# A change to a kernel

A Trainium2 kernel in raw Bass. Each change is traced through the code before it is run; then its result is given, and at the end why.

## The inputs

From the reference program:

~~~python
kernel_name = 'mk_gnn_preln_d1_gnn_r8_a14c38'
_drawn_inputs = setup_inputs
def setup_inputs(seed: int=0):
    np.random.seed(seed)
    _w = jnp.asarray
    def _rec_inputs():
        import jax
        import jax.numpy as jnp
        _gk = jax.random.key(seed)
        x = -0.000202 + 1 * jax.random.normal(jax.random.fold_in(_gk, 1), (6250, 128), jnp.float32)
        _s = jax.random.randint(jax.random.fold_in(_gk, 2), (50000,), 0, 6250, jnp.int32)
        _d = jax.random.randint(jax.random.fold_in(_gk, 3), (50000,), 0, 6250, jnp.int32)
        _loop = jnp.arange(6250, dtype=jnp.int32)
        src = jnp.concatenate([_s, _d, _loop])
        dst = jnp.concatenate([_d, _s, _loop])
        _o = jnp.argsort(dst, stable=True)
        src = src[_o]
        dst = dst[_o]
        edge_attr_128 = -8.16379e-05 + 0.999858 * jax.random.normal(jax.random.fold_in(_gk, 12), (106250, 128), jnp.float32)
        return (x, src, dst, edge_attr_128)
    x, src, dst, edge_attr_128 = _rec_inputs()
    def _L0_gnn_setup():
        import jax, jax.numpy as jnp
        import numpy as np
        N_NODES = 6250
        N_EDGES = 100000
        F_X = 128
        F_E = 128
        HIDDEN = 512
        F_OUT = 128
        key = jax.random.key(seed)
        k1, k2, k3, k4, k5, k6 = jax.random.split(key, 6)
        nodes = jax.random.normal(k1, (N_NODES, F_X), dtype=jnp.float32)
        edge_attr = jax.random.normal(k2, (N_EDGES, F_E), dtype=jnp.float32)
        senders = jax.random.randint(k3, (N_EDGES,), 0, N_NODES, dtype=jnp.int32)
        receivers = jax.random.randint(k4, (N_EDGES,), 0, N_NODES, dtype=jnp.int32)
        W1 = jax.random.normal(k5, (F_E + F_X, HIDDEN), dtype=jnp.float32) * (1.0 / np.sqrt(F_E + F_X))
        b1 = jnp.zeros((HIDDEN,), dtype=jnp.float32)
        W2 = jax.random.normal(k6, (HIDDEN, F_OUT), dtype=jnp.float32) * (1.0 / np.sqrt(HIDDEN))
        b2 = jnp.zeros((F_OUT,), dtype=jnp.float32)
        return {'nodes': nodes, 'edge_attr': edge_attr, 'senders': senders, 'receivers': receivers, 'W1': W1, 'b1': b1, 'W2': W2, 'b2': b2}
    _L0_gnn_all = _L0_gnn_setup()
    _L0_gnn_in = {k: v for k, v in _L0_gnn_all.items() if k in ('W1', 'b1', 'W2', 'b2')}
    del _L0_gnn_all
    return {'x': x, 'src': src, 'dst': dst, 'edge_attr_128': edge_attr_128, 'L0_gnn_W1': _L0_gnn_in['W1'], 'L0_gnn_b1': _L0_gnn_in['b1'], 'L0_gnn_W2': _L0_gnn_in['W2'], 'L0_gnn_b2': _L0_gnn_in['b2']}
def setup_inputs(seed=0):
    import zlib
    import numpy as np
    out = dict(_drawn_inputs(seed))
    spreads = {'L0_gnn_b1': (0.0, 0.1), 'L0_gnn_b2': (0.0, 0.1)}
    factors = {}
    for name, (base, spread) in spreads.items():
        noise = np.random.default_rng([zlib.crc32(name.encode()), seed]).standard_normal(out[name].shape)
        drawn = base * np.exp(spread * noise) if base else spread * noise
        out[name] = jnp.asarray(drawn.astype(out[name].dtype))
    for name, factor in factors.items():
        out[name] = (out[name] * factor).astype(out[name].dtype)
    return out
~~~

## The kernel

This version passes the check below. Parts that the changes do not touch are left out, as marked.

~~~python
from contextlib import ExitStack
import concourse.bass as bass
from concourse import mybir
P = 128
F32 = mybir.dt.float32
F32R = mybir.dt.float32r
I32 = mybir.dt.int32
ALU = mybir.AluOpType
ACT = mybir.ActivationFunctionType
AX_X = mybir.AxisListType.X
G = 3
CHUNK = P * G
W = 32
TILES = 4
ROUND = TILES * CHUNK
RING = 8
HOTS = 8
BLOCK = 2 * P
SLACK = 3 * CHUNK
WIDE = 512
CLEARS = 8
def graph_layer(nc, x, dst, edge_attr, W1, b1, W2, b2, out):
    N, F = x.shape
    E = edge_attr.shape[0]
    H = W1.shape[1]
    HT = H // P
    MEAN = E // N
    FULL = E // CHUNK
    REST = E - FULL * CHUNK
    GR = 7
    KREST = REST // GR
    NR = FULL // TILES
    NROUNDS = NR + 1
    NB = -(-N // BLOCK)
    NLAST = N - (NB - 1) * BLOCK
    NWIDE = -(-(N + W) // WIDE)
    CC = FULL - 2 * P
# ... lines 38 to 45 left out
    for b in range(NB - 1):
        assert ROUND * rounds_by(b) - SLACK >= MEAN * BLOCK * (b + 1) or rounds_by(b) == NROUNDS
    ROUNDS = [list(range(rounds_by(b - 1) if b else 0, rounds_by(b))) for b in range(NB)]
    assert max(len(r) for r in ROUNDS) <= 4
    def chunks_of(r):
        return [FULL] if r == NR else list(range(r * TILES, (r + 1) * TILES))
    def chunks_by(b):
# ... lines 53 to 69 stand in the diff
            return ctx.enter_context(nc.sbuf_tensor(name, shape, dt))
        def sem(name):
            return ctx.enter_context(nc.semaphore(name))
        edges = sb("edges", [P, RING, TILES * G * F])
        aggT = sb("aggT", [P, NWIDE * WIDE])
        hT_hi = sb("hT_hi", [P, N], F32R)
        hT_lo = sb("hT_lo", [P, N], F32R)
        xs = sb("xs", [P, NB, 2 * F])
        onehot = sb("onehot", [P, HOTS, TILES * G, W])
        relA = sb("relA", [P, CHUNK])
        relB = sb("relB", [P, CHUNK])
# ... lines 81 to 84 left out
        colA = sb("colA", [P, 8])
        colB = sb("colB", [P, 8])
        colC = sb("colC", [CC, 8])
        colD = sb("colD", [1, 8])
        limit = sb("limit", [P, 3])
        base_tab = sb("base_tab", [1, NROUNDS * TILES], I32)
# ... lines 91 to 93 left out
        ident = sb("ident", [P, P])
        sums = sb("sums", [P, 2, 4 * F])
        w1 = sb("w1", [P, 2, H])
# ... lines 97 to 100 left out
        w2 = sb("w2", [P, HT, F])
        b1_row = sb("b1_row", [HT, P])
        b1_col = sb("b1_col", [P, HT])
# ... lines 104 to 113 left out
        outrow = sb("outrow", [P, 2, 2 * F])
        early = hidden[:, :, :].rearrange("p t n -> p (t n)").bitcast(I32)
        dstA = early[:, 0:CHUNK]
        dstB = early[:, CHUNK:2 * CHUNK]
        dstC = early[0:CC, 2 * CHUNK:3 * CHUNK]
        dstD = early[0:1, 3 * CHUNK:3 * CHUNK + REST]
# ... lines 120 to 124 left out
        bank = [ctx.enter_context(nc.psum_tensor(f"bank{i}", [P, 512], F32)) for i in range(8)]
# ... lines 126 to 128 left out
        hid_ps = [bank[3], bank[4], bank[6], bank[7]]
        out_ps = bank[5]
        row_ps = bank[5]
# ... lines 132 to 137 stand in the diff
        b2_landed = sem("b2_landed")
        w1_landed = sem("w1_landed")
        w2_landed = sem("w2_landed")
        edges_landed = [sem(f"edges_landed{i}") for i in range(RING)]
# ... lines 142 to 146 left out
        agg_cleared = sem("agg_cleared")
        rel_ready = sem("rel_ready")
        rel_turned = sem("rel_turned")
        rel_copied = sem("rel_copied")
        bases_turned = sem("bases_turned")
        bases_ready = sem("bases_ready")
        overrun_ready = sem("overrun_ready")
        overrun_turned = sem("overrun_turned")
# ... lines 155 to 167 left out
        b1_ready = sem("b1_ready")
# ... lines 169 to 175 left out
        hidden_summed = sem("hidden_summed")
        hidden_ready = sem("hidden_ready")
# ... lines 178 to 183 stand in the diff
        wide_turned = sem("wide_turned")
        wide_copied = sem("wide_copied")
# ... lines 186 to 190 left out
        rounds_v = edge_attr[0:FULL * CHUNK, :].rearrange("(r t p g) f -> p r t (g f)", p=P, g=G, t=TILES)
        chunks_v = edge_attr[0:FULL * CHUNK, :].rearrange("(c p g) f -> p c (g f)", p=P, g=G)
        rest_v = edge_attr[FULL * CHUNK:E, :].rearrange("(p g) f -> p (g f)", g=GR)
        x_v = x[0:(NB - 1) * BLOCK, :].rearrange("(b p j) f -> p b (j f)", p=P, j=2)
        x_last_v = x[(NB - 1) * BLOCK:N, :].rearrange("(p j) f -> p (j f)", j=2)
        out_v = out[0:(NB - 1) * BLOCK, :].rearrange("(b p j) f -> p b (j f)", p=P, j=2)
# ... lines 197 to 199 left out
        def _(sp):
            def load(r):
                if r >= RING:
                    sp.wait_ge(round_summed, r - RING + 1)
                slot = r % RING
                if r == NR:
                    sp.dma_start(edges[0:KREST, slot, 0:GR * F], rest_v).then_inc(edges_landed[slot], 16)
                else:
                    sp.dma_start(edges[:, slot, :].rearrange("p (t n) -> p t n", t=TILES),
                                 rounds_v[:, r, :, :]).then_inc(edges_landed[slot], 16)
            def load_x(b):
                if b - 3 >= 4:
                    sp.wait_ge(x_landed[b % 4], 16 * ((b - 3) // 4))
                sp.dma_start(xs[:, b, :], x_v[:, b, :]).then_inc(x_landed[b % 4], 16)
            def store(n, s):
                sp.wait_ge(out_added, n + 1)
                bs = blocks_of(s)
# ... lines 217 to 244 stand in the diff
                with sp.Fori(0, FULL) as c:
                    sp.wait_ge(wide_summed, c * NWIDE + 1)
# ... lines 247 to 257 stand in the diff
                w, par = width(b), b % 2
                pool.wait_ge(stats_ready, b + 1)
                if b >= 2:
                    pool.wait_ge(xn_ready, b - 1)
                nc.gpsimd.tensor_scalar(var[0:w, par, :], meanvar[0:w, par, :, 1], 1e-5, None,
                                        ALU.add).then_inc(var_ready, 1)
# ... lines 264 to 270 left out
            nc.gpsimd.memset(ident[:, :], 0.0).then_inc(const_step, 1)
            nc.gpsimd.iota(iota_i[:, 0:WIDE], [[1, WIDE]], base=0, channel_multiplier=0).then_inc(iota_i_ready, 1)
            for i in range(3):
                nc.gpsimd.iota(limit_i[:, i:i + 1], [[0, 1]], base=i * P * CHUNK - SLACK,
                               channel_multiplier=CHUNK).then_inc(const_step, 1)
            nc.gpsimd.memset(power[:, :], -0.5).then_inc(const_step, 1)
            pool.wait_ge(const_step, 5)
            nc.gpsimd.affine_select(out=ident[:, :], in_=ident[:, :], compare_op=ALU.not_equal, fill=1.0,
# ... lines 279 to 298 stand in the diff
                if b >= 2:
                    act.wait_ge(h_turned, b - 1)
                for j in range(2):
                    ins = nc.scalar.activation(xn[0:w, par, j, :], xs[0:w, b, j * F:(j + 1) * F], ACT.Relu,
                                               bias=shift[0:w, par, j:j + 1], scale=rstd[0:w, par, j:j + 1])
                ins.then_inc(xn_ready, 1)
            def h_out(b):
                w = width(b)
                act.wait_ge(h_turned, b + 1)
                nc.scalar.activation(hT_hi[:, b * BLOCK:b * BLOCK + 2 * w], tr_ps[:, 0:2 * w],
                                     ACT.Copy).then_inc(hT_hi_ready, 1)
            def copy_sums(k):
                act.wait_ge(round_summed, rounds_by(k))
                if k >= 2:
                    act.wait_ge(sums_turned, k - 1)
                rows, n = (W, F) if k == NB - 1 else (P, len(ROUNDS[k]) * F)
                nc.scalar.activation(sums[0:rows, k % 2, 0:n], sums_ps[0:rows, 0:n], ACT.Copy).then_inc(sums_copied, 1)
            def round_agg(b, added, halves, n):
                act.wait_ge(agg_added, added)
                if not (isinstance(n, int) and n == 0):
                    act.wait_ge(hidden_summed, n * HT)
                nc.scalar.activation(agg_hi[:, halves].rearrange("f (j p) -> f j p", j=2),
                                     aggT[:, bass.ds(b * BLOCK, halves.stop - halves.start)
                                          ].rearrange("f (p j) -> f j p", j=2), ACT.Copy).then_inc(agg_hi_ready, 1)
            def relu(n, s):
                cols = cols_of(s)
                for t in range(HT):
                    act.wait_ge(hidden_summed, n * HT + t + 1)
                    if t == 0 and not (isinstance(n, int) and n == 0):
                        act.wait_ge(out_summed, n)
                    nc.scalar.activation(hidden[:, t, 0:cols], hid_ps[t][:, 0:cols], ACT.Relu,
# ... lines 330 to 353 stand in the diff
            again = act.value_load(flag[0:1, 0:1], min_val=0, max_val=1)
# ... lines 355 to 366 stand in the diff
        def _(dve):
            links = [0]
            def link(ins):
                links[0] += 1
                ins.then_inc(vec_step, 1)
                dve.wait_ge(vec_step, links[0])
            def build(r):
# ... lines 374 to 382 left out
                nc.vector.tensor_tensor(hot, of.unsqueeze(2).to_broadcast([p, n, W]),
                                        iota[0:p, 0:W].unsqueeze(1).to_broadcast([p, n, W]),
# ... lines 385 to 392 stand in the diff
                    dve.wait_ge(x_landed[b % 4], 16 * ((b - 3) // 4 + 1))
                for j in range(2):
                    nc.vector.bn_stats(halves[0:w, par, j, :], xs[0:w, b, j * F:(j + 1) * F]).then_inc(halves_ready, 1)
# ... lines 396 to 398 left out
                for j in range(2):
                    ins = nc.vector.bn_aggr(meanvar[0:w, par, j, :], halves[0:w, par, j, :])
                ins.then_inc(stats_ready, 1)
            def add_b2(b):
                w = width(b)
                dve.wait_ge(xn_ready, b + 1)
                if b == 0:
                    dve.wait_ge(b2_landed, 16)
                r = xs[0:w, b, :].rearrange("p (j f) -> p j f", j=2)
                nc.vector.tensor_tensor(r, r, b2_all[0:w, :].unsqueeze(1).to_broadcast([w, 2, F]),
                                        ALU.add).then_inc(residual_ready, 1)
            def rest_of_h(b):
                w = width(b)
                dve.wait_ge(hT_hi_ready, b + 1)
                cols = slice(b * BLOCK, b * BLOCK + 2 * w)
                nc.vector.tensor_tensor(hT_lo[:, cols], tr_ps[:, 0:2 * w], hT_hi[:, cols].bitcast(F32),
                                        ALU.subtract).then_inc(hT_lo_ready, 1)
            def rest_of_agg(n, b, halves):
                dve.wait_ge(agg_hi_ready, n + 1)
                split = lambda t: t.rearrange("f (j p) -> f j p", j=2)
                nc.vector.tensor_tensor(split(agg_lo[:, halves]),
                                        aggT[:, bass.ds(b * BLOCK, halves.stop - halves.start)
                                             ].rearrange("f (p j) -> f j p", j=2),
                                        split(agg_hi[:, halves].bitcast(F32)), ALU.subtract).then_inc(agg_lo_ready, 1)
            def finish(n, s):
                bs = blocks_of(s)
# ... lines 425 to 442 stand in the diff
                _, bases = nc.values_load_multi_w_load_instructions(
                    base_tab[0:1, first:last], engines=[dve.engine], min_val=0, max_val=N - 1,
                    skip_runtime_bounds_check_because="clamped when written")
                return bases
            def add_sums(k, bases):
                first, last = (chunks_by(k - 1) if k else 0), chunks_by(k)
                dve.wait_ge(sums_turned, k + 1)
                if k:
                    dve.wait_ge(agg_added, first)
                order = list(range(first, last, 2)) + list(range(first + 1, last, 2))
                for n, c in enumerate(order):
                    if c == first + 1:
                        dve.wait_ge(agg_added, first + n)
# ... lines 456 to 462 left out
            def turned_ab(i, done, first=0, last=P):
                nc.vector.tensor_copy(
                    relT[:, i * P + first:i * P + last, :].rearrange("p c g -> p g c"),
                    hid_ps[i][:, 0:G * P].rearrange("p (g c) -> p g c", c=P)[:, :, first:last]).then_inc(done, 1)
            def turned_cd(done):
                nc.vector.tensor_copy(relT[:, 2 * P:FULL, :].rearrange("p c g -> p g c"),
                                      misc_ps[:, 0:G * CC].rearrange("p (g c) -> p g c", c=CC)).then_inc(done, 1)
                nc.vector.tensor_copy(relT_rest[0:KREST, :], misc_ps[0:KREST, 64:64 + GR]).then_inc(done, 1)
            def overrun(col, rel, lim):
                link(nc.vector.tensor_reduce(col[:, 1:2], rel[:, :], AX_X, ALU.max))
                link(nc.vector.tensor_reduce(col[:, 2:3], rel[:, :], AX_X, ALU.min))
                if lim is None:
                    link(nc.vector.tensor_scalar(col[:, 3:4], col[:, 0:1], float(-MEAN), float(FULL * CHUNK - SLACK),
                                                 ALU.mult, ALU.add))
                else:
                    link(nc.vector.scalar_tensor_tensor(col[:, 3:4], col[:, 0:1], float(-MEAN), lim, ALU.mult, ALU.add))
                link(nc.vector.scalar_tensor_tensor(col[:, 4:5], col[:, 2:3], -1.0, col[:, 3:4], ALU.mult, ALU.max))
# ... lines 480 to 486 stand in the diff
            dve.wait_ge(iota_ready, 1)
            for r in ROUNDS[0]:
                build(r)
            turned_ab(0, rel_copied, 4 * TILES, P)
# ... lines 491 to 543 stand in the diff
                    link(nc.vector.tensor_copy(over[:, 1:2], colD[:, 5:6]))
                    dve.wait_ge(over_read, 1)
# ... lines 546 to 555 stand in the diff
            with dve.If(again > 0):
                dve.wait_ge(round_summed, NROUNDS)
                for col, rel in ((colA, relA), (colB, relB), (colC, relC), (colD, relD)):
                    nc.vector.tensor_scalar(rel[:, :], rel[:, :], col[:, 0:1], None, ALU.add).then_inc(wide_rel_ready, 1)
                for j in range(NWIDE):
                    nc.vector.memset(wide_base[:, j:j + 1], float(j * WIDE)).then_inc(wide_rel_ready, 1)
                dve.wait_ge(agg_hi_ready, NB)
                nc.vector.memset(aggT[:, :], 0.0).then_inc(wide_added, 1)
# ... lines 564 to 569 left out
                def wide(c, of, p, g):
                    with dve.Fori(0, NWIDE) as j:
# ... lines 572 to 582 left out
                        win = aggT[:, bass.ds(j * WIDE, WIDE)]
                        nc.vector.tensor_tensor(win, sums_ps[:, :], win, ALU.add).then_inc(wide_added, 1)
                with dve.Fori(0, FULL) as c:
                    wide(c, relT[:, bass.ds(c, 1), :].rearrange("p c g -> p (c g)"), P, G)
                wide(FULL, relT_rest[0:KREST, :], KREST, GR)
                def again_group(n, s):
# ... lines 589 to 596 stand in the diff
        def _(pe):
            def turn_ab(i, rel):
                for g in range(G):
                    ins = nc.tensor.transpose(hid_ps[i][:, g * P:(g + 1) * P], rel[:, g:CHUNK:G], ident[:, :])
                return ins
            def turn_cd():
                for g in range(G):
                    nc.tensor.transpose(misc_ps[:, g * CC:(g + 1) * CC], relC[:, g:CHUNK:G], ident[0:CC, 0:CC])
# ... lines 605 to 618 stand in the diff
                    pe.wait_ge(onehot_ready, r + 1)
                    if r == NR:
                        for g in range(GR):
                            ins = nc.tensor.matmul(sums_ps[0:W, cols], onehot[0:KREST, hots, g, :],
                                                   edges[0:KREST, slot, g * F:(g + 1) * F], start=(g == 0),
                                                   stop=(g == GR - 1))
                    else:
                        for g in range(G):
                            for t in range(TILES):
                                e = t * G + g
                                ins = nc.tensor.matmul(sums_ps[t * W:(t + 1) * W, cols], onehot[:, hots, e, :],
                                                       edges[:, slot, e * F:(e + 1) * F], start=(g == 0),
                                                       stop=(g == G - 1))
                    ins.then_inc(round_summed, 1)
            def turn_sums(k):
                pe.wait_ge(sums_copied, k + 1)
                if k >= 1:
                    pe.wait_ge(agg_added, chunks_by(k - 1))
                rows = W if k == NB - 1 else P
                for i in range(len(ROUNDS[k])):
                    ins = nc.tensor.transpose(turn_ps[:, i * F:i * F + rows], sums[0:rows, k % 2, i * F:(i + 1) * F],
                                              ident[0:rows, 0:rows])
                ins.then_inc(sums_turned, 1)
            def turn_x(b):
                w, par = width(b), b % 2
                pe.wait_ge(xn_ready, b + 1)
                if b >= 1:
                    pe.wait_ge(hT_lo_ready, b)
                for j in range(2):
                    ins = nc.tensor.transpose(tr_ps[:, j * w:(j + 1) * w], xn[0:w, par, j, :], ident[0:w, 0:w])
                ins.then_inc(h_turned, 1)
# ... lines 650 to 661 left out
            def layer1_agg(n, s, done):
                cols = cols_of(s)
                pe.wait_ge(agg_lo_ready, done)
                for t in range(HT):
                    to = slice(t * P, (t + 1) * P)
                    products = ((w1_hi, agg_hi), (w1_hi, agg_lo), (w1_lo, agg_hi))
                    for i, (wt, v) in enumerate(products):
                        ins = nc.tensor.matmul(hid_ps[t][:, 0:cols], wt[:, 0, to], v[:, 0:cols], start=False, stop=(i == 2))
                    ins.then_inc(hidden_summed, 1)
            def layer2(n, s):
                if not (isinstance(n, int) and n == 0):
                    pe.wait_ge(out_added, n)
                pe.wait_ge(hidden_ready, n * HT + HT)
                at = 0
                for i, b in enumerate(blocks_of(s)):
                    w = width(b)
                    for j in range(2):
                        for t in range(HT):
                            ins = nc.tensor.matmul(out_ps[0:w, (2 * i + j) * F:(2 * i + j + 1) * F],
                                                   hidden[:, t, at:at + w], w2[:, t, :], start=(t == 0), stop=(t == HT - 1))
                        at += w
                ins.then_inc(out_summed, 1)
# ... lines 684 to 722 stand in the diff
            pe.wait_ge(flag_ready, 1)
            again = pe.value_load(flag[0:1, 0:1], min_val=0, max_val=1)
            with pe.If(again > 0):
                pe.wait_ge(wide_rel_ready, 4)
                pe.wait_ge(out_added, NS)
                turn_ab(0, relA)
                turn_ab(1, relB)
                turn_cd().then_inc(wide_turned, 1)
                pe.wait_ge(wide_copied, 4)
                nc.tensor.transpose(row_ps[0:1, 0:P], colA[:, 0:1], ident[:, :]).then_inc(wide_summed, 1)
                def wide(c, kp, gs):
                    with pe.Fori(0, NWIDE) as j:
# ... lines 735 to 737 left out
                        for g in range(gs):
                            ins = nc.tensor.matmul(sums_ps[:, :], edges[0:kp, 0, g * F:(g + 1) * F],
                                                   wide_hot[0:kp, g * WIDE:(g + 1) * WIDE], start=(g == 0),
                                                   stop=(g == gs - 1))
                        ins.then_inc(wide_summed, 1)
                with pe.Fori(0, FULL) as c:
                    wide(c, P, G)
                wide(FULL, KREST, GR)
                def again_group(n, s):
# ... lines 747 to 754 stand in the diff
def kernel(**inputs):
    import numpy as _np
# ... lines 757 to 769 left out
~~~

## The check

Each version is built for the chip and then run in the instruction-level simulator with its race detector on. The run must end, and the outputs must be finite and agree with the reference within bounds. A version can fail by a data race, a semaphore race, a deadlock, NaN or inf, wrong values, a read of memory that it has not written, or a refusal by the build. The simulator fills memory that was never written with NaN and refuses most reads of bytes that still belong to an earlier tile.

## Change 1, to the kernel above

~~~diff
--- before.py
+++ after.py
@@ -53,17 +53,29 @@
         return min(rounds_by(b) * TILES, FULL) + (rounds_by(b) == NROUNDS)
     def width(b):
         return NLAST // 2 if isinstance(b, int) and b == NB - 1 else P
-    NS = (NB + 1) // 2
+    ONES = 3
+    NS = (NB + ONES) // 2
+    assert (NB - ONES) % 2 == 0
     def blocks_of(s):
-        if not isinstance(s, int):
-            return [s * 2 - 1, s * 2]
-        return [b for b in (2 * s - 1, 2 * s) if b >= 0]
+        if isinstance(s, int) and s < ONES:
+            return [s]
+        return [s * 2 - ONES, s * 2 - ONES + 1]
     def start_of(s):
-        return s * (2 * BLOCK) - BLOCK if not isinstance(s, int) or s else 0
+        return s * BLOCK if isinstance(s, int) and s < ONES else s * (2 * BLOCK) - ONES * BLOCK
+    def group_of(b):
+        return b if b < ONES else (b + ONES) // 2
+    def group1(k):
+        b = k - 1
+        return group_of(b) if b >= 0 and blocks_of(group_of(b))[-1] == b else None
+    def group2(k):
+        return group1(k - 1)
+    EARLY = ONES
+    FLAG = 11
+    assert group1(FLAG) is not None and group2(FLAG) is None
     def cols_of(s):
         return sum(2 * width(b) for b in blocks_of(s))
     def place(b):
-        first = BLOCK if b and b % 2 == 0 else 0
+        first = BLOCK if b >= ONES and (b - ONES) % 2 else 0
         return slice(first, first + 2 * width(b))
     with ExitStack() as ctx:
         def sb(name, shape, dt=F32):
@@ -132,6 +144,7 @@
         misc_ps = bank[7]
         dst_landed = [sem(f"dst_landed{i}") for i in range(4)]
         x_first_landed = sem("x_first_landed")
+        x_next_landed = sem("x_next_landed")
         x_landed = [sem(f"x_landed{i}") for i in range(4)]
         x_last_landed = sem("x_last_landed")
         b1_landed = sem("b1_landed")
@@ -178,6 +191,7 @@
         out_summed = sem("out_summed")
         out_added = sem("out_added")
         over_read = sem("over_read")
+        stored_one = [sem(f"stored_one{i}") for i in range(2)]
         stored = sem("stored")
         vec_step = sem("vec_step")
         wide_rel_ready = sem("wide_rel_ready")
@@ -217,28 +231,37 @@
                 if isinstance(s, int) and s == NS - 1:
                     sp.dma_start(out_v[:, bs[0], :], outrow[:, 0, :]).then_inc(stored, 16)
                     sp.dma_start(out_last_v, outrow[0:width(NB - 1), 1, :]).then_inc(stored, 16)
+                elif len(bs) == 1:
+                    sp.dma_start(out_v[:, s, :], outrow[:, s % 2, :]).then_inc(stored_one[s % 2] if n < NS else stored, 16)
                 else:
-                    sp.dma_start(out_v[:, bass.ds(bs[0], len(bs)), :], outrow[:, 0:len(bs), :]).then_inc(stored, 16)
+                    sp.dma_start(out_v[:, bass.ds(bs[0], 2), :], outrow[:, :, :]).then_inc(stored, 16)
             sp.dma_start(dstA[:, :], dst[0:P * CHUNK].rearrange("(c e) -> c e", e=CHUNK)).then_inc(dst_landed[0], 16)
             load(0)
-            sp.dma_start(dstB[:, :], dst[P * CHUNK:2 * P * CHUNK].rearrange("(c e) -> c e", e=CHUNK)
-                         ).then_inc(dst_landed[1], 16)
-            sp.dma_start(dstC[:, :], dst[2 * P * CHUNK:FULL * CHUNK].rearrange("(c e) -> c e", e=CHUNK)
-                         ).then_inc(dst_landed[2], 16)
-            sp.dma_start(dstD[:, :], dst[FULL * CHUNK:E].rearrange("(a e) -> a e", a=1)).then_inc(dst_landed[3], 16)
-            for r in range(1, RING):
+            load(1)
+            sp.dma_start(w1[:, :, :], W1.rearrange("(t p) h -> p t h", p=P)).then_inc(w1_landed, 16)
+            load(2)
+            sp.dma_start(xs[:, 1:3, :], x_v[:, 1:3, :]).then_inc(x_next_landed, 16)
+            load(3)
+            load(4)
+            sp.dma_start(w2[:, :, :], W2.rearrange("(t p) f -> p t f", p=P)).then_inc(w2_landed, 16)
+            for r in range(5, RING):
                 load(r)
             for k in range(NB):
                 if 3 <= k + 3 < NB - 1:
                     load_x(k + 3)
+                if k + 3 == NB - 1:
+                    sp.dma_start(xs[0:NLAST // 2, NB - 1, :], x_last_v).then_inc(x_last_landed, 16)
+                early = k <= EARLY + 1
+                if early and group2(k - 1) is not None:
+                    store(group2(k - 1), group2(k - 1))
                 for r in ROUNDS[k]:
                     if r + RING < NROUNDS:
                         load(r + RING)
-                if k >= 3 and k % 2 == 1:
-                    store((k - 3) // 2, (k - 3) // 2)
+                if not early and group2(k - 1) is not None:
+                    store(group2(k - 1), group2(k - 1))
             store(NS - 2, NS - 2)
             store(NS - 1, NS - 1)
-            sp.wait_ge(stored, 16 * (NS + 1))
+            sp.wait_ge(stored, 16 * (NS - ONES + 1))
             sp.wait_ge(flag_ready, 1)
             again = sp.value_load(flag[0:1, 0:1], min_val=0, max_val=1)
             with sp.If(again > 0):
@@ -247,11 +270,12 @@
                     sp.dma_start(edges[:, 0:1, 0:G * F], chunks_v[:, bass.ds(c, 1), :]).then_inc(wide_landed, 16)
                 sp.wait_ge(wide_summed, FULL * NWIDE + 1)
                 sp.dma_start(edges[0:KREST, 0, 0:GR * F], rest_v).then_inc(wide_landed, 16)
-                store(NS, 0)
-                with sp.Fori(1, NS - 1) as s:
+                for s in range(ONES):
+                    store(NS + s, s)
+                with sp.Fori(ONES, NS - 1) as s:
                     store(NS + s, s)
                 store(2 * NS - 1, NS - 1)
-                sp.wait_ge(stored, 16 * (2 * NS + 2))
+                sp.wait_ge(stored, 16 * (2 * NS - ONES + 2))
         @block.gpsimd
         def _(pool):
             def spread(b):
@@ -279,20 +303,27 @@
                                     base=0, pattern=[[-1, P]], channel_multiplier=1).then_inc(ident_ready, 1)
             nc.gpsimd.tensor_copy(limit[:, :], limit_i[:, :]).then_inc(limit_ready, 1)
             n = NWIDE * WIDE // CLEARS
-            for i in range(CLEARS):
-                nc.gpsimd.memset(aggT[:, i * n:(i + 1) * n], 0.0).then_inc(agg_cleared, 1)
-                if i < 2:
-                    spread(i)
-            for b in range(2, NB):
+            def clear(first, last):
+                for i in range(first, last):
+                    nc.gpsimd.memset(aggT[:, i * n:(i + 1) * n], 0.0).then_inc(agg_cleared, 1)
+            clear(0, 1)
+            pool.wait_ge(rel_ready, 1)
+            clear(1, 6)
+            pool.wait_ge(rel_ready, 4)
+            spread(0)
+            clear(6, CLEARS)
+            for b in range(1, NB):
                 spread(b)
         @block.scalar
         def _(act):
-            act.dma_start(xs[:, 0:3, :], x_v[:, 0:3, :]).then_inc(x_first_landed, 16)
-            act.dma_start(w1[:, :, :], W1.rearrange("(t p) h -> p t h", p=P)).then_inc(w1_landed, 16)
+            act.dma_start(xs[:, 0, :], x_v[:, 0, :]).then_inc(x_first_landed, 16)
+            act.dma_start(dstB[:, :], dst[P * CHUNK:2 * P * CHUNK].rearrange("(c e) -> c e", e=CHUNK)
+                          ).then_inc(dst_landed[1], 16)
+            act.dma_start(dstC[:, :], dst[2 * P * CHUNK:FULL * CHUNK].rearrange("(c e) -> c e", e=CHUNK)
+                          ).then_inc(dst_landed[2], 16)
+            act.dma_start(dstD[:, :], dst[FULL * CHUNK:E].rearrange("(a e) -> a e", a=1)).then_inc(dst_landed[3], 16)
             act.dma_start(b1_row[:, :], b1.rearrange("(t p) -> t p", p=P)).then_inc(b1_landed, 16)
             act.dma_start(b2_all[:, :], b2.partition_broadcast(P)).then_inc(b2_landed, 16)
-            act.dma_start(w2[:, :, :], W2.rearrange("(t p) f -> p t f", p=P)).then_inc(w2_landed, 16)
-            act.dma_start(xs[0:NLAST // 2, NB - 1, :], x_last_v).then_inc(x_last_landed, 16)
             def normalise(b):
                 w, par = width(b), b % 2
                 act.wait_ge(rstd_ready, b + 1)
@@ -330,24 +361,31 @@
                                          bias=b1_col[:, t:t + 1]).then_inc(hidden_ready, 1)
             act.wait_ge(iota_i_ready, 1)
             nc.scalar.activation(iota[:, :], iota_i[:, 0:WIDE], ACT.Copy).then_inc(iota_ready, 1)
-            normalise(0)
-            normalise(1)
             act.wait_ge(w1_landed, 16)
             nc.scalar.activation(w1_hi[:, :, :], w1[:, :, :], ACT.Copy).then_inc(w1_hi_ready, 1)
-            for k in range(NB):
-                h_out(k)
-                copy_sums(k)
-                if k == 0:
-                    act.wait_ge(rel_turned, 3)
-                    act.wait_ge(rel_copied, 5)
-                    nc.scalar.activation(b1_col[:, :], misc_ps[:, 96:96 + HT], ACT.Copy).then_inc(b1_ready, 1)
-                    act.wait_ge(b1_ready, 1)
-                if k >= 1:
-                    round_agg(k - 1, chunks_by(k - 1), place(k - 1), k // 2)
-                if k % 2 == 1:
-                    relu(k // 2, k // 2)
-                if k + 2 < NB:
-                    normalise(k + 2)
+            normalise(0)
+            act.wait_ge(rel_turned, 3)
+            act.wait_ge(rel_copied, 5)
+            nc.scalar.activation(b1_col[:, :], misc_ps[:, 96:96 + HT], ACT.Copy).then_inc(b1_ready, 1)
+            h_out(0)
+            copy_sums(0)
+            act.wait_ge(b1_ready, 1)
+            for k in range(1, NB):
+                early = k <= EARLY
+                if k >= 2:
+                    h_out(k - 1)
+                if not early:
+                    copy_sums(k)
+                round_agg(k - 1, chunks_by(k - 1), place(k - 1), group_of(k - 1))
+                if group1(k) is not None:
+                    relu(group1(k), group1(k))
+                if k == 1:
+                    normalise(1)
+                if early:
+                    copy_sums(k)
+                if k + 1 < NB:
+                    normalise(k + 1)
+            h_out(NB - 1)
             round_agg(NB - 1, FULL + 1, place(NB - 1), NS - 1)
             relu(NS - 1, NS - 1)
             act.wait_ge(flag_ready, 1)
@@ -355,12 +393,13 @@
             with act.If(again > 0):
                 act.wait_ge(wide_added, FULL * NWIDE + NWIDE + 1)
                 def again_group(n, s):
-                    act.wait_ge(stored, 16 * (NS + 1) if isinstance(s, int) and s == 0 else 16 * (n + 1))
+                    act.wait_ge(stored, 16 * (n - ONES + 1))
                     for i, b in enumerate(blocks_of(s)):
                         round_agg(b, FULL + 1, slice(i * BLOCK, i * BLOCK + 2 * width(b)), n)
                     relu(n, s)
-                again_group(NS, 0)
-                with act.Fori(1, NS - 1) as s:
+                for s in range(ONES):
+                    again_group(NS + s, s)
+                with act.Fori(ONES, NS - 1) as s:
                     again_group(NS + s, s)
                 again_group(2 * NS - 1, NS - 1)
         @block.vector
@@ -385,8 +424,10 @@
                                         ALU.is_equal).then_inc(onehot_ready, 1)
             def stats(b):
                 w, par = width(b), b % 2
-                if b < 3:
+                if b == 0:
                     dve.wait_ge(x_first_landed, 16)
+                elif b < 3:
+                    dve.wait_ge(x_next_landed, 16)
                 elif b == NB - 1:
                     dve.wait_ge(x_last_landed, 16)
                 else:
@@ -425,18 +466,23 @@
                 dve.wait_ge(out_summed, n + 1)
                 if isinstance(n, int):
                     dve.wait_ge(residual_ready, min(bs[-1] + 1, NB))
-                    if 1 <= n < NS:
-                        dve.wait_ge(stored, 16 * n)
+                    if len(bs) == 1 and 2 <= n < ONES:
+                        dve.wait_ge(stored_one[n % 2], 16 * (n // 2))
+                    if n == ONES:
+                        dve.wait_ge(stored_one[0], 16 * ((ONES + 1) // 2))
+                        dve.wait_ge(stored_one[1], 16 * (ONES // 2))
+                    if ONES < n < NS:
+                        dve.wait_ge(stored, 16 * (n - ONES))
                 if isinstance(s, int) and s == NS - 1:
                     for i, b in enumerate(bs):
                         w = width(b)
                         ins = nc.vector.tensor_tensor(outrow[0:w, i, :], out_ps[0:w, i * 2 * F:(i + 1) * 2 * F],
                                                       xs[0:w, b, :], ALU.add)
+                elif len(bs) == 1:
+                    ins = nc.vector.tensor_tensor(outrow[:, s % 2, :], out_ps[:, 0:2 * F], xs[:, s, :], ALU.add)
                 else:
-                    m = len(bs)
-                    ins = nc.vector.tensor_tensor(outrow[:, 0:m, :],
-                                                  out_ps[:, 0:m * 2 * F].rearrange("p (b f) -> p b f", b=m),
-                                                  xs[:, bass.ds(bs[0], m), :], ALU.add)
+                    ins = nc.vector.tensor_tensor(outrow[:, :, :], out_ps[:, :].rearrange("p (b f) -> p b f", b=2),
+                                                  xs[:, bass.ds(bs[0], 2), :], ALU.add)
                 ins.then_inc(out_added, 1)
             def load_bases(k):
                 first, last = (chunks_by(k - 1) if k else 0), chunks_by(k)
@@ -480,7 +526,6 @@
                 nc.vector.scalar_tensor_tensor(col[:, 5:6], col[:, 1:2], float(-(W - 1)), col[:, 4:5], ALU.add,
                                                ALU.max).then_inc(overrun_ready, 1)
             relative(0, dstA, colA, relA)
-            stats(0)
             dve.wait_ge(rel_turned, 1)
             turned_ab(0, rel_copied, 0, 4 * TILES)
             dve.wait_ge(rel_copied, 1)
@@ -491,53 +536,58 @@
             relative(1, dstB, colB, relB)
             relative(2, dstC, colC, relC)
             relative(3, dstD, colD, relD)
-            stats(1)
+            dve.wait_ge(bases_turned, 1)
+            nc.vector.tensor_scalar(base_tab[:, 0:P], row_ps[0:1, 0:P], 0.0, float(N - 1), ALU.max,
+                                    ALU.min).then_inc(bases_ready, 1)
+            stats(0)
             dve.wait_ge(w1_hi_ready, 1)
             nc.vector.tensor_tensor(w1_lo[:, :, :], w1[:, :, :], w1_hi[:, :, :].bitcast(F32),
                                     ALU.subtract).then_inc(w1_ready, 1)
-            for k in range(NB):
-                if k >= 1:
-                    if k == 1:
-                        dve.wait_ge(agg_cleared, CLEARS)
-                    add_sums(k - 1, bases)
-                rest_of_h(k)
-                if k >= 1:
-                    rest_of_agg(k - 1, k - 1, place(k - 1))
-                if k == 0:
-                    dve.wait_ge(rel_turned, 2)
-                    turned_ab(1, rel_copied)
-                    dve.wait_ge(rel_turned, 3)
-                    turned_cd(rel_copied)
-                    dve.wait_ge(bases_turned, 1)
-                    nc.vector.tensor_scalar(base_tab[:, 0:FULL], row_ps[0:1, 0:FULL], 0.0, float(N - 1), ALU.max,
-                                            ALU.min).then_inc(bases_ready, 1)
-                    nc.vector.tensor_scalar(base_tab[:, FULL:FULL + 1], colD[:, 0:1], 0.0, float(N - 1), ALU.max,
-                                            ALU.min).then_inc(bases_ready, 1)
-                    add_b2(0)
-                    dve.wait_ge(rel_copied, 5)
-                    dve.wait_ge(bases_ready, 2)
+            dve.wait_ge(rel_turned, 2)
+            turned_ab(1, rel_copied)
+            dve.wait_ge(rel_turned, 3)
+            turned_cd(rel_copied)
+            dve.wait_ge(bases_turned, 2)
+            nc.vector.tensor_scalar(base_tab[:, P:FULL], row_ps[0:1, P:FULL], 0.0, float(N - 1), ALU.max,
+                                    ALU.min).then_inc(bases_ready, 1)
+            nc.vector.tensor_scalar(base_tab[:, FULL:FULL + 1], colD[:, 0:1], 0.0, float(N - 1), ALU.max,
+                                    ALU.min).then_inc(bases_ready, 1)
+            rest_of_h(0)
+            dve.wait_ge(rel_copied, 5)
+            build(ROUNDS[1][0])
+            stats(1)
+            dve.wait_ge(bases_ready, 3)
+            bases = load_bases(0)
+            for k in range(1, NB):
+                if k >= 2:
+                    rest_of_h(k - 1)
+                if k == 1:
+                    dve.wait_ge(agg_cleared, CLEARS)
+                add_sums(k - 1, bases)
+                if k == 1:
+                    for r in ROUNDS[1][1:]:
+                        build(r)
+                rest_of_agg(k - 1, k - 1, place(k - 1))
                 if k + 1 < NB:
                     for r in ROUNDS[k + 1]:
                         build(r)
-                if k + 2 < NB:
-                    stats(k + 2)
-                if k + 1 < NB:
-                    add_b2(k + 1)
-                if k == 2:
+                    stats(k + 1)
+                add_b2(k - 1)
+                if k == 6:
                     dve.wait_ge(limit_ready, 1)
                     overrun(colA, relA, limit[:, 0:1])
-                if k == 3:
+                if k == 7:
                     overrun(colB, relB, limit[:, 1:2])
-                if k == 4:
+                if k == 8:
                     overrun(colC, relC, limit[0:CC, 2:3])
                     overrun(colD, relD, None)
-                if k == 5:
+                if k == 9:
                     apart = w1[0:1, 0, 0:FULL - 1]
                     link(nc.vector.tensor_tensor(apart, base_tab[:, 2:FULL + 1], base_tab[:, 0:FULL - 1],
                                                  ALU.subtract))
                     link(nc.vector.tensor_reduce(over[:, 2:3], apart, AX_X, ALU.min))
                     link(nc.vector.tensor_scalar(over[:, 2:3], over[:, 2:3], -1.0, float(W), ALU.mult, ALU.add))
-                if k == 7:
+                if k == FLAG:
                     dve.wait_ge(overrun_turned, 1)
                     nc.vector.tensor_reduce(over[:, 0:1], row_ps[0:1, 0:FULL], AX_X, ALU.max).then_inc(over_read, 1)
                     dve.wait_ge(overrun_ready, 4)
@@ -546,10 +596,12 @@
                     link(nc.vector.tensor_reduce(colD[:, 6:7], over[:, :], AX_X, ALU.max))
                     nc.vector.tensor_scalar(flag[:, :], colD[:, 6:7], 0.0, None, ALU.is_gt).then_inc(flag_ready, 1)
                 bases = load_bases(k)
-                if k >= 2 and k % 2 == 0:
-                    finish((k - 2) // 2, (k - 2) // 2)
+                if group2(k) is not None:
+                    finish(group2(k), group2(k))
+            rest_of_h(NB - 1)
             add_sums(NB - 1, bases)
             rest_of_agg(NB - 1, NB - 1, place(NB - 1))
+            add_b2(NB - 1)
             finish(NS - 1, NS - 1)
             dve.wait_ge(flag_ready, 1)
             again = dve.value_load(flag[0:1, 0:1], min_val=0, max_val=1)
@@ -589,8 +641,9 @@
                     for i, b in enumerate(blocks_of(s)):
                         rest_of_agg(NB + b, b, slice(i * BLOCK, i * BLOCK + 2 * width(b)))
                     finish(n, s)
-                again_group(NS, 0)
-                with dve.Fori(1, NS - 1) as s:
+                for s in range(ONES):
+                    again_group(NS + s, s)
+                with dve.Fori(ONES, NS - 1) as s:
                     again_group(NS + s, s)
                 again_group(2 * NS - 1, NS - 1)
         @block.tensor
@@ -605,14 +658,15 @@
                 for g in range(GR):
                     ins = nc.tensor.transpose(misc_ps[0:KREST, 64 + g:65 + g], relD[0:1, g:REST:GR], ident[0:1, 0:1])
                 return ins
-            def turn_columns(i):
-                nc.tensor.transpose(row_ps[0:1, 0:P], colA[:, i:i + 1], ident[:, :])
+            def turn_column_a(i):
+                return nc.tensor.transpose(row_ps[0:1, 0:P], colA[:, i:i + 1], ident[:, :])
+            def turn_columns_bc(i):
                 nc.tensor.transpose(row_ps[0:1, P:2 * P], colB[:, i:i + 1], ident[:, :])
                 return nc.tensor.transpose(row_ps[0:1, 2 * P:FULL], colC[:, i:i + 1], ident[0:CC, 0:CC])
-            def sum_rounds(k):
-                if k >= 1:
+            def sum_rounds(k, first=0, last=4):
+                if k >= 1 and first == 0:
                     pe.wait_ge(sums_copied, k)
-                for i, r in enumerate(ROUNDS[k]):
+                for i, r in list(enumerate(ROUNDS[k]))[first:last]:
                     slot, hots = r % RING, r % HOTS
                     cols = slice(i * F, (i + 1) * F)
                     pe.wait_ge(edges_landed[slot], 16 * (r // RING + 1))
@@ -684,39 +738,56 @@
             pe.wait_ge(ident_ready, 1)
             pe.wait_ge(rel_ready, 1)
             turn_ab(0, relA).then_inc(rel_turned, 1)
+            turn_column_a(0).then_inc(bases_turned, 1)
+            sum_rounds(0, 0, 2)
+            pe.wait_ge(rel_ready, 2)
+            turn_ab(1, relB).then_inc(rel_turned, 1)
+            pe.wait_ge(rel_ready, 4)
+            pe.wait_ge(b1_landed, 16)
+            nc.tensor.transpose(misc_ps[:, 96:96 + HT], b1_row[:, :], ident[0:HT, 0:HT])
+            turn_cd().then_inc(rel_turned, 1)
+            pe.wait_ge(bases_ready, 1)
+            turn_columns_bc(0).then_inc(bases_turned, 1)
+            sum_rounds(0, 2, 3)
             turn_x(0)
-            for k in range(NB):
-                sum_rounds(k)
-                if k == 0:
-                    pe.wait_ge(rel_ready, 2)
-                    turn_ab(1, relB).then_inc(rel_turned, 1)
-                    pe.wait_ge(rel_ready, 4)
-                    pe.wait_ge(b1_landed, 16)
-                    nc.tensor.transpose(misc_ps[:, 96:96 + HT], b1_row[:, :], ident[0:HT, 0:HT])
-                    turn_cd().then_inc(rel_turned, 1)
-                    turn_columns(0).then_inc(bases_turned, 1)
+            sum_rounds(0, 3, 4)
+            turn_sums(0)
+            for k in range(1, NB):
+                one, two = group1(k), group2(k)
                 if k == 1:
                     pe.wait_ge(w1_ready, 1)
                     pe.wait_ge(rel_copied, 5)
                     pe.wait_ge(b1_ready, 1)
                 if k == 2:
                     pe.wait_ge(w2_landed, 16)
-                    pe.wait_ge(bases_ready, 1)
-                if k == 8:
+                    pe.wait_ge(bases_ready, 2)
+                if k == FLAG + 1:
                     pe.wait_ge(over_read, 1)
-                if k % 2 == 1:
-                    layer1_h(k // 2, k // 2)
-                if k >= 2 and k % 2 == 0:
-                    layer2((k - 2) // 2, (k - 2) // 2)
-                turn_sums(k)
-                if k + 1 < NB:
-                    turn_x(k + 1)
-                if k == 7:
+                if k <= EARLY:
+                    sum_rounds(k, 0, 1)
+                    if two is not None:
+                        layer2(two, two)
+                        sum_rounds(k, 1, 2)
+                    layer1_h(one, one)
+                    layer1_agg(one, one, blocks_of(one)[-1] + 1)
+                    sum_rounds(k, 1 if two is None else 2, 4)
+                    turn_x(k)
+                    turn_sums(k)
+                else:
+                    sum_rounds(k)
+                    if two is not None:
+                        layer2(two, two)
+                    if one is not None:
+                        layer1_h(one, one)
+                    turn_x(k)
+                    turn_sums(k)
+                    if one is not None:
+                        layer1_agg(one, one, blocks_of(one)[-1] + 1)
+                if k == FLAG:
                     pe.wait_ge(overrun_ready, 4)
-                    pe.wait_ge(out_added, 3)
-                    turn_columns(5).then_inc(overrun_turned, 1)
-                if k % 2 == 1:
-                    layer1_agg(k // 2, k // 2, blocks_of(k // 2)[-1] + 1)
+                    pe.wait_ge(out_added, group1(FLAG))
+                    turn_column_a(5)
+                    turn_columns_bc(5).then_inc(overrun_turned, 1)
             layer1_h(NS - 1, NS - 1)
             layer1_agg(NS - 1, NS - 1, NB)
             layer2(NS - 1, NS - 1)
@@ -747,8 +818,9 @@
                     layer1_h(n, s)
                     layer1_agg(n, s, NB + blocks_of(s)[-1] + 1)
                     layer2(n, s)
-                again_group(NS, 0)
-                with pe.Fori(1, NS - 1) as s:
+                for s in range(ONES):
+                    again_group(NS + s, s)
+                with pe.Fori(ONES, NS - 1) as s:
                     again_group(NS + s, s)
                 again_group(2 * NS - 1, NS - 1)
 _INS = ["x", "dst", "edge_attr_128", "L0_gnn_W1", "L0_gnn_b1", "L0_gnn_W2", "L0_gnn_b2"]
~~~

### Trace

1. Diff in order.
 - Helpers: `ONES = 3`, `NS`, `blocks_of`, `start_of`, `group_of/1/2`, `place`.
 - Semaphores: `x_next_landed`, `stored_one[2]`.
 - SP: stores split by semaphore; dst B to D leave; W1, W2, x blocks 1, 2 and the last x block arrive.
 - Pool: clears interleaved with `rel_ready` waits.
 - ACT: new DMA list, loop from k=1, `h_out` one block late.
 - DVE: `finish` waits, `base_tab` in three writes, loop shifted, overrun at k=6 to 9, flag at 11.
 - PE: row turns split in bank 5, partial `sum_rounds`, new loop order.
 - Replay branch: single groups unrolled, counts changed.

2. Constants. N=6250 and E=106250 give MEAN=17, FULL=276, CC=20, REST=266, KREST=38, NROUNDS=70, NB=25, NLAST=106. NS=(25+3)//2=14 and 22 is even. The printed assertion gives 4, 7, 10, 13 and 15 rounds for the first blocks. Block 23 needs 69, so the last block has round 69 only.

3. Do groups cover every block? s=0,1,2 are single; s=3 is [3,4]; s=13 is [23,24]. `start_of(3)`=1536-768=768=3·256, and `start_of(13)`=5888=23·256. `place(3)` starts at 0 and `place(4)` at 256. `group1` gives 0,1,2 at k=1,2,3, None at 4, 3 at 5, 6 at 11. `group2` gives 0,1,2 at 2,3,4, None at 5, 3 at 6, 12 at 24. DVE finishes 0 to 12 in the loop and 13 after it. SP's `group2(k-1)` reaches group 11 at k=23, then 12 and 13 follow. None is skipped or doubled.

4. Startup banks. `turn_ab(0)` writes bank 3, and `turn_column_a(0)` writes bank 5 columns 0:128 and raises `bases_turned` to 1. DVE reads them after `wait_ge(bases_turned, 1)`. Can PE's B and C turns collide in bank 5? PE waits `bases_ready` 1, which that DVE read raises. DVE reads P:FULL after `bases_turned` 2, and `bases_ready` reaches 3 before `load_bases(0)`. PE's k=2 wait for 2 covers both bank reads before `layer2(0)` writes there. No overlap.

5. Bank 7 is both `misc_ps` and `hid_ps[3]`. PE puts b1 and C/D turns there, `rel_turned` 3. DVE copies them, making `rel_copied` 1+1+1+2=5; ACT waits for 5 and then reads columns 96:100. PE at k=1 waits `w1_ready`, `rel_copied` 5 and `b1_ready` before `layer1_h(0)`. The bank is free by then.

6. Does startup form a wait cycle? DVE: `relative(0)`, turned A, builds 0 to 3, relatives 1 to 3, first bases, `stats(0)`. Of DVE, PE's first two rounds need only `onehot_ready` 2, and its later turns need `rel_ready` 4 and, for columns B and C, `bases_ready` 1, all already raised. Pool passes `rel_ready` 4 and runs `spread(0)` after `stats_ready` 1. ACT normalises block 0, PE turns it after round 2. ACT's `rel_copied` 5 precedes DVE's `rest_of_h(0)`, which needs only `h_out(0)`. PE then sums round 3, ACT copies, PE turns the sums. DVE meanwhile builds round 4, runs `stats(1)` and reaches k=1. It progresses.

7. k=1. PE sums round 4 and then layer1 needs `agg_lo_ready` 1. DVE waits `agg_cleared` 8, adds 16 chunks, builds 5 and 6, and `rest_of_agg(0)` needs ACT's `round_agg`, which needs `agg_added` 16. ACT has no earlier blocked line there: `copy_sums(1)` stands after `relu` and `normalise(1)`. PE next sums 5 and 6 and turns x block 1 after `xn_ready` 2. The late `copy_sums` is what prevents a cycle.

8. k=2 and 3. `layer2(0)` needs `hidden_ready` 4 from k=1. ACT `relu(1)` needs `out_summed` 1, issued by PE before `layer1_h(1)`. `round_agg(1)` reuses columns 0:256 only after `hidden_summed` 4; `round_agg(2)` after 8. DVE adds block 1 after `sums_turned` 2 from PE k=1. For k=3, `layer2(1)` needs `out_added` 1 from DVE k=2. Slices (0,1),(1,2),(2,4) cover three rounds once, and the `sums_copied` wait stands on the first. Are earlier onehots overwritten? Only rounds 8 to 12 reuse slots at those builds; the corresponding guard in `build` is among omitted lines, and its function is not changed. Its possible requirement, round_summed r-7, is at most 5 at k=2, already met, so no new cycle appears.

9. Middle and last trips. At k=5 PE sums, then `layer1_h(3)` after block 4 was turned at k=4. ACT's `h_out(4)` opens its k=5, and DVE's `rest_of_h(4)` opens its own. `turn_x(5)` waits `hT_lo_ready` 5 and gets it. At k=24 `turn_x(24)` needs 24 from `rest_of_h(23)`; ACT and DVE process block 24 after their loops, before PE's final layer1. Waits inside `layer1_h` are not printed, but the producers needed for its blocks are upstream.

10. Statistics buffers. `stats(k+1)` reuses parity k-1 after `rest_of_h(k-1)`, which follows pool, ACT and PE for that block. For `stats(2)`, `rest_of_h(0)` precedes. Loads cover block 0, 1:3, 3 to 23, and 24 at SP k=21; its stats are at DVE k=23. `add_b2(k-1)` waits `xn_ready` k; `finish` waits for its last block, 25 for group 13.

11. Stores. Slots are 0,1,0 for singles. `finish(2)` waits `stored_one[0]` 16; store 2 cannot issue before `out_added` 3, so its increments cannot meet that wait. `finish(3)` waits 32 and 16. `finish(4)` waits `stored` 16, `finish(13)` 160. Ten pair stores plus two last DMAs give 192=16·12, SP's count. The Trainium skill's DMA page warns about two DMAs filling one semaphore's lower count; each reuse here is issued after the preceding wait, and the last two are awaited by their total.

12. Could SP's early stores starve loads? At k=3 it waits for `finish(0)`, DVE k=2. Loads through round 17 are already issued while PE k=2 needs only round 9. At k=4 the same holds with rounds 20 and 12.

13. Flag trip k=11. Overruns finish at k=8. The last `layer2` is group 5 at k=10, and PE waits `out_added` 6 before writing bank 5. Its preceding `agg_lo_ready` 11 comes earlier in DVE's k=11. DVE reads after `overrun_turned`, and PE k=12 waits `over_read` before `layer2(6)`. `apart` overwrites w1 at k=9, long after both splits.

14. Replay. First pass leaves `stored` 12·16; n=14 waits 12, n=15 waits 13, n=27 waits 25. With the first pass's 12, three singles, ten pairs and two final DMAs give 27, equal to 28-3+2. Symbolic s goes to the pair branch, with no comparison of symbolic n.

15. The riskiest access is bank 5's split row turns against DVE's reads and the first `layer2`; `pe.wait_ge(bases_ready, 1)` and the k=2 wait for 2 close it. No unclosed fault remains, so the forecast is a pass, with the remaining doubt in the omitted wait lines.

Verdict before the run: it passes the check (chance of passing: 88 in 100).

### Result

The version passed the check. It also gave the right result on a Trainium2 chip.

## Why change 1 passed

A near version failed with a semaphore race:

~~~text
SemaphoreRace: DVE (I-1637) waits for semaphore $162 stored >= 16, which can be met by SP (I-89) (incremented it to 16) and also by SP (I-99) (incremented it to 32): on hardware the wait may pass after either.
~~~

From that version to this one:

~~~diff
--- before.py
+++ after.py
@@ -192,4 +192,5 @@
         out_added = sem("out_added")
         over_read = sem("over_read")
+        stored_one = [sem(f"stored_one{i}") for i in range(2)]
         stored = sem("stored")
         vec_step = sem("vec_step")
@@ -232,5 +233,5 @@
                     sp.dma_start(out_last_v, outrow[0:width(NB - 1), 1, :]).then_inc(stored, 16)
                 elif len(bs) == 1:
-                    sp.dma_start(out_v[:, s, :], outrow[:, s % 2, :]).then_inc(stored, 16)
+                    sp.dma_start(out_v[:, s, :], outrow[:, s % 2, :]).then_inc(stored_one[s % 2] if n < NS else stored, 16)
                 else:
                     sp.dma_start(out_v[:, bass.ds(bs[0], 2), :], outrow[:, :, :]).then_inc(stored, 16)
@@ -261,5 +262,5 @@
             store(NS - 2, NS - 2)
             store(NS - 1, NS - 1)
-            sp.wait_ge(stored, 16 * (NS + 1))
+            sp.wait_ge(stored, 16 * (NS - ONES + 1))
             sp.wait_ge(flag_ready, 1)
             again = sp.value_load(flag[0:1, 0:1], min_val=0, max_val=1)
@@ -275,5 +276,5 @@
                     store(NS + s, s)
                 store(2 * NS - 1, NS - 1)
-                sp.wait_ge(stored, 16 * (2 * NS + 2))
+                sp.wait_ge(stored, 16 * (2 * NS - ONES + 2))
         @block.gpsimd
         def _(pool):
@@ -393,5 +394,5 @@
                 act.wait_ge(wide_added, FULL * NWIDE + NWIDE + 1)
                 def again_group(n, s):
-                    act.wait_ge(stored, 16 * (n + 1))
+                    act.wait_ge(stored, 16 * (n - ONES + 1))
                     for i, b in enumerate(blocks_of(s)):
                         round_agg(b, FULL + 1, slice(i * BLOCK, i * BLOCK + 2 * width(b)), n)
@@ -467,7 +468,10 @@
                     dve.wait_ge(residual_ready, min(bs[-1] + 1, NB))
                     if len(bs) == 1 and 2 <= n < ONES:
-                        dve.wait_ge(stored, 16 * (n - 1))
-                    if len(bs) == 2 and n < NS:
-                        dve.wait_ge(stored, 16 * n)
+                        dve.wait_ge(stored_one[n % 2], 16 * (n // 2))
+                    if n == ONES:
+                        dve.wait_ge(stored_one[0], 16 * ((ONES + 1) // 2))
+                        dve.wait_ge(stored_one[1], 16 * (ONES // 2))
+                    if ONES < n < NS:
+                        dve.wait_ge(stored, 16 * (n - ONES))
                 if isinstance(s, int) and s == NS - 1:
                     for i, b in enumerate(bs):
~~~

The weakest place is reuse of `outrow` slot 0 by `finish(2)`. Group 2 stores from `s % 2` = 0, as group 0 did, while group 1's store may still be in flight.

The near version sent both stores to `stored`, and `finish(2)` waited for `16 * (n - 1)` = 16. SP may issue store 1 after `out_added` 2, and DVE raises that before it reaches `finish(2)`. Nothing orders store 1 after that wait or after store 0's increment. The message names the wait and SP's I-89 and I-99, likely stores 0 and 1. The Trainium skill's DMA page says two DMAs in flight on one semaphore can fill a lower count before the first has landed, so slot 0 could be overwritten while store 0 still reads it. No chip run of the near version is shown (not run).

Here `stored_one[s % 2]` splits them. `finish(2)` waits `stored_one[0]` ≥ 16, and only store 0 can meet it, because store 2 needs `out_added` 3, which `finish(2)` itself raises. `finish(3)` waits 32 and 16, the full totals of stores 0 and 2 and of store 1. Groups after `ONES` wait `16 * (n - ONES)`, and the next store on `stored` is issued only after that wait. The rule comes from the message and the skill page; the order comes from the code.

The trace in hindsight. Step 11 decided it: store 2 "cannot issue before `out_added` 3", so one store alone can meet the wait for 16, and `finish(3)` waits both full totals.

The recounts agree: 10 pair stores plus 2 last DMAs give 12, and the replay adds 15 for 27.

Step 8 guessed at the guard inside `build`, and step 9 relied on unprinted waits in `layer1_h`. The pass settles, for the simulated schedule, the doubts about wait cycles in steps 6 to 8 and 12. The chip run shows a right result there.

Step 15 named bank 5 as the riskiest access. The near version's run points instead to the `outrow` reuse that step 11 had closed. No run shows whether the replay branch was taken.

To carry over. When a change lets two stores be in flight from two slots of one buffer, check each wait on their semaphore for less than the total of all issued stores: every store that it does not count must be ordered after the wait or after the increments that it counts. One semaphore per slot, or a next store issued only after the wait or after the counted increments, makes the count name one store.
